# A change to a kernel

A Trainium2 kernel in raw Bass. Each change is traced through the code before it is run; then its result is given, and at the end why.

## The inputs

From the reference program:

~~~python
kernel_name = 'mk_dlrm_tower_d1_rec_r8_3e0854'
~~~

The reference program's inputs, by name, type and shape:

~~~text
dense_ctx: float32 [2048, 16]
ids: int32 [2048, 27]
tbl_0: float32 [1250, 128]
tbl_1: float32 [12500, 128]
tbl_2: float32 [125000, 128]
tbl_3: float32 [1250, 128]
tbl_4: float32 [1000, 128]
tbl_5: float32 [1250, 128]
tbl_6: float32 [12500, 128]
tbl_7: float32 [12500, 128]
tbl_8: float32 [12500, 128]
tbl_9: float32 [1250, 128]
tbl_10: float32 [1250, 128]
tbl_11: float32 [1250, 128]
tbl_12: float32 [1000, 128]
tbl_13: float32 [12500, 128]
tbl_14: float32 [12500, 128]
tbl_15: float32 [1250, 128]
tbl_16: float32 [1000, 128]
tbl_17: float32 [1250, 128]
tbl_18: float32 [12500, 128]
tbl_19: float32 [1000, 128]
tbl_20: float32 [12500, 128]
tbl_21: float32 [1250, 128]
tbl_22: float32 [1000, 128]
tbl_23: float32 [1250, 128]
tbl_24: float32 [1250, 128]
tbl_25: float32 [1000, 128]
tbl_26: float32 [1250, 128]
W_top1: float32 [367, 512]
b_top1: float32 [512]
W_top2: float32 [512, 256]
b_top2: float32 [256]
W_top3: float32 [256, 1]
~~~

## The kernel

This version passes the check below.

~~~python
from contextlib import ExitStack
import concourse.bass as bass
from concourse import mybir
ALU = mybir.AluOpType
ACT = mybir.ActivationFunctionType
F32 = mybir.dt.float32
F32R = mybir.dt.float32r
F16 = mybir.dt.float16
I32 = mybir.dt.int32
P = 128
DMA = 16
SPLIT_ROWS = 125
ONEHOT = (4, 12, 16, 19, 22, 25, 24, 26)
GATHERED = ((0, 1, 4), (5, 1, 4), (9, 1, 3), (13, 1, 3), (17, 3, 3), (18, 3, 2))
def weight_order(F, rows):
    pair = {}
    for i in range(F):
        for j in range(i + 1, F):
            pair[i, j] = len(pair)
    order = [pair[min(i, (i + s) % F), max(i, (i + s) % F)]
             for s in range(F // 2, 0, -1) for i in range(F - 1, -1, -1)]
    return order + list(range(len(pair), rows))
def dlrm_tower(nc, dense_ctx, ids, tables, W1, b1, W2, b2, W3, out):
    batch, F = ids.shape
    D = tables[0].shape[1]
    ND = dense_ctx.shape[1]
    H1, H2 = W1.shape[1], W2.shape[1]
    TILES = batch // P
    UT = 2
    UNITS = TILES // UT
    UB = UT * P
    GROUP = 4
    QP = P // GROUP
    PAIRS = F * (F - 1) // 2
    K1 = -(-(PAIRS + ND) // P)
    C1, C2 = H1 // P, H2 // P
    assert D == P and F <= QP and PAIRS + ND == W1.shape[0] and TILES % UT == 0
    TG = [[f0 + step * n for n in range(count)] for f0, step, count in GATHERED]
    NT = len(TG)
    TH = NT // 2
    assert NT % 2 == 0 and sorted(sum(TG, []) + list(ONEHOT)) == list(range(F))
    slot_of = {f: n for n, f in enumerate(sum(TG, []))}
    NF = len(slot_of)
    NO = len(ONEHOT)
    VR = SPLIT_ROWS
    chunks = [tables[f].shape[0] // VR for f in ONEHOT]
    first_chunk = [sum(chunks[:n]) for n in range(NO)]
    CMAX = max(chunks)
    kinds = sorted(set(chunks))
    RP = NO // 2
    CH = CMAX // 2
    assert all(tables[f].shape[0] % (2 * VR) == 0 and tables[f].shape[0] < 2048 for f in ONEHOT)
    assert NO % 4 == 0 and all(chunks[2 * r] == chunks[2 * r + 1] for r in range(RP))
    SG = 4
    NS = P // GROUP // SG
    S = F // 2
    assert F % 2 and S * F == PAIRS
    BLOCKS = ((0, S + 1, 1, F, 0), (S + 1, F, S + 2, F, 0), (S + 1, F, 0, S, 1))
    DRAM_ROWS = F * (S + 2 * F)
    Z_START = F * F - S * F - (F - 1)
    z_parts = [(c, min(P, PAIRS - c * P)) for c in range(K1)]
    dense_row = PAIRS - (K1 - 1) * P
    assert 0 < dense_row and dense_row + ND <= P
    ZD = DMA * (K1 + 1)
    MS = C1 + C2 + 1
    RELUS = C1 + C2
    def steps(line):
        return [(step[0], int(step[1])) for step in line.split()]
    PHASE_A = steps("T0 O0 G0 G1 G2 T1 G3 G4 O1 G5 T2 G6 G7 O2 C0 T3 O3 C1 O4 T4 O5 C2 T5 O6 Z0 O7 C3")
    PHASE_B = steps("T0 M0 M1 G0 G1 T1 M2 G2 M3 T2 G3 H0 G4 T3 M4 G5 M5 G6 T4 G7 M6 T5 H1")
    FIRST_A = steps("O0 O1 C0 T0 T1 O2 T2 O3 C1 T3 O4 T4 O5 C2 T5 O6 O7 C3")
    FIRST_B = steps("T0 G0 G1 T1 G2 H0 G3 T2 G4 H1 G5 T3 G6 T4 G7 T5")
    every = sorted([("O", h) for h in range(2 * RP)] + [("T", q) for q in range(NT)] * 2 +
                   [("G", s) for s in range(NS)] + [("H", 0), ("H", 1)] +
                   [("C", r) for r in range(RP)])
    assert sorted(FIRST_A + FIRST_B) == every
    assert sorted(PHASE_A + PHASE_B) == sorted(every + [("G", s) for s in range(NS)] +
                                               [("M", m) for m in range(MS)] + [("Z", 0)])
    with ExitStack() as ctx:
        def sb(name, shape, dt=F32):
            return ctx.enter_context(nc.sbuf_tensor(name, shape, dt))
        def bank(name):
            return ctx.enter_context(nc.psum_tensor(name, [P, 4, P], F32))
        def sem(name):
            return ctx.enter_context(nc.semaphore(name))
        ids_sb = sb("ids_sb", [P, TILES, F], I32)
        idx = sb("idx", [P, UT, F], I32)
        idsT = sb("idsT", [NO, TILES, P], F16)
        wide = sb("wide", [P, TILES * P])
        denseT = wide[0:ND, :].rearrange("d (t p) -> d t p", t=TILES)
        y_sb = wide[QP:QP + 1, :].rearrange("o (p t) -> o p t", t=TILES)
        W1_sb = [sb(f"W1_sb{n}", [P, K1, H1], F32R) for n in range(2)]
        W2_sb = [sb(f"W2_sb{n}", [P, C1, H2], F32R) for n in range(2)]
        W3_sb = [sb(f"W3_sb{n}", [P, C2], F32R) for n in range(2)]
        W3_raw = sb("W3_raw", [P, C2])
        b1_sb = sb("b1_sb", [P, C1])
        b2_sb = sb("b2_sb", [P, C2])
        ident = sb("ident", [P, P])
        number = [sb(f"number{c}", [VR, c], I32) for c in kinds]
        numberf = [sb(f"numberf{c}", [VR, c]) for c in kinds]
        high = sb("high", [VR, sum(chunks), D], F32R)
        low = sb("low", [VR, sum(chunks), D], F32R)
        index = sb("index", [VR, NO, UB], F16)
        onehot = [sb(f"onehot{n}", [VR, 2, CH, UB], F32R) for n in range(2)]
        E = sb("E", [P, NF, D])
        ET = sb("ET", [P, UT, P, QP])
        Gs_all = sb("Gs_all", [P, F, P])
        Gs = [Gs_all[P // UT * u:P // UT * u + F, :, :] for u in range(UT)]
        RAW = F // CH
        raw = [Gs_all[0:VR, n * CH:(n + 1) * CH, :] for n in range(RAW)]
        spread_rows = [nc.dram_tensor(f"spread_rows{u}", [DRAM_ROWS, P], F32, kind="Internal").ap() for u in range(UT)]
        ids_rows = nc.dram_tensor("ids_rows", [UNITS, NO * UB], F16, kind="Internal").ap()
        whole = sb("whole", [P, K1 * H1])
        rows = whole[:, 0:TILES * (QP + ND)].rearrange("p (t c) -> p t c", t=TILES)
        W1_raw = whole[:, :].rearrange("p (c n) -> p c n", c=K1)
        W2_raw = whole[:, 0:C1 * H2].rearrange("p (c n) -> p c n", c=C1)
        Z = whole[:, 0:K1 * UB].rearrange("p (c b) -> p c b", c=K1)
        hidden = whole[:, K1 * UB:(K1 + 2) * UB].rearrange("p (n b) -> p n b", n=2)
        Zs = [sb(f"Zs{n}", [P, K1, UB], F32R) for n in range(2)]
        h1 = [sb(f"h1_{n}", [P, C1, UB], F32R) for n in range(2)]
        h2 = [sb(f"h2_{n}", [P, C2, UB], F32R) for n in range(2)]
        psT = [bank(f"psT{n}") for n in range(2)]
        psG = [bank(f"psG{n}") for n in range(2)]
        psO = [bank(f"psO{n}") for n in range(2)]
        psM = [bank(f"psM{n}") for n in range(2)]
        def flat(b):
            return b[:, :, :].rearrange("p a b -> p (a b)")
        def half(b, n):
            return flat(b)[:, n * UB:(n + 1) * UB]
        ids_landed = sem("ids_landed")
        dense_landed = sem("dense_landed")
        bias_landed = sem("bias_landed")
        cleared = sem("cleared")
        ident_ready = sem("ident_ready")
        numbers_made = sem("numbers_made")
        rows_ready = sem("rows_ready")
        raw_landed = [sem(f"raw_landed{n}") for n in range(RAW)]
        high_ready = sem("high_ready")
        low_ready = sem("low_ready")
        W_landed = [sem(f"W{n}_landed") for n in (1, 2, 3)]
        W_high = sem("W_high")
        W_low = sem("W_low")
        idx_ready = sem("idx_ready")
        gathered = [sem(f"gathered{q}") for q in range(NT)]
        slot_free = sem("slot_free")
        rows_t_done = sem("rows_t_done")
        rows_t_dve = sem("rows_t_dve")
        rows_t_act = sem("rows_t_act")
        t_done = sem("t_done")
        et_dve = sem("et_dve")
        et_act = sem("et_act")
        ids_written = sem("ids_written")
        index_landed = sem("index_landed")
        onehot_ready = sem("onehot_ready")
        o_done = sem("o_done")
        o_copied = sem("o_copied")
        g_done = sem("g_done")
        gs_copied = sem("gs_copied")
        rows_landed = [sem(f"rows_landed{u}") for u in range(UT)]
        z_landed = [sem(f"z_landed{u}") for u in range(UT)]
        z_high = sem("z_high")
        z_low = sem("z_low")
        m_done = sem("m_done")
        relu_done = sem("relu_done")
        relu_low = sem("relu_low")
        y_ready = sem("y_ready")
        out_landed = sem("out_landed")
        block = ctx.enter_context(nc.Block())
        def wait_since(eng, semaphore, count):
            if not (isinstance(count, int) and count <= 0):
                eng.wait_ge(semaphore, count)
        row_banks = [psT[0], psT[1], psG[0], psG[1]]
        o_banks = [psO, psM]
        RG = TILES // 4
        assert RG == len(row_banks)
        QUARTERS = 2 * NO
        def quarter(n):
            table = n // 4 * 2 + n % 2
            count = chunks[table] // 2
            return table, n // 2 % 2 * count, count
        def weight_rows(c):
            return min(P, W1.shape[0] - c * P)
        @block.sync
        def _(sp):
            sp.dma_start(ids_sb[:], ids.rearrange("(p t) f -> p t f", t=TILES)).then_inc(ids_landed, DMA)
            def load_quarter(n):
                table, c0, count = quarter(n)
                if n >= RAW:
                    sp.wait_ge(low_ready, n - RAW + 1)
                sp.dma_start(raw[n % RAW][:, 0:count, :],
                             tables[ONEHOT[table]].rearrange("(p c) d -> p c d", p=VR)[:, c0:c0 + count, :])\
                  .then_inc(raw_landed[n % RAW], DMA)
            load_quarter(0)
            sp.dma_start(rows[:, :, QP:], dense_ctx.rearrange("(p t) f -> p t f", t=TILES)).then_inc(dense_landed, DMA)
            for n in range(1, RAW):
                load_quarter(n)
            with nc.allow_non_contiguous_dma("vectors, once"):
                sp.dma_start(W3_raw[:], W3.rearrange("(c p) n -> p (c n)", p=P)).then_inc(W_landed[2], DMA)
                sp.dma_start(b1_sb[:], b1.rearrange("(c p) -> p c", p=P)).then_inc(bias_landed, DMA)
                sp.dma_start(b2_sb[:], b2.rearrange("(c p) -> p c", p=P)).then_inc(bias_landed, DMA)
            def write_ids(g0, g1):
                sp.wait_ge(rows_t_dve, g1)
                t0, t1 = 4 * g0, 4 * g1
                sp.dma_start(ids_rows[t0 // UT:t1 // UT, :].rearrange("i (k b) -> k i b", k=NO),
                             idsT[:, t0:t1, :].rearrange("k (i u) p -> k i (u p)", u=UT)).then_inc(ids_written, DMA)
            def load_index(i, first=False):
                if not first:
                    sp.wait_ge(onehot_ready, 2 * RP * i)
                sp.dma_start(index[:].rearrange("v k b -> v (k b)"),
                             ids_rows[bass.ds(i, 1), :].to_broadcast([VR, NO * UB])).then_inc(index_landed, DMA)
            write_ids(0, 1)
            sp.wait_ge(ids_written, DMA)
            load_index(0, True)
            write_ids(1, RG)
            for n in range(RAW, QUARTERS):
                load_quarter(n)
            sp.wait_ge(rows_t_dve, RG)
            sp.wait_ge(rows_t_act, RG)
            for c in range(K1):
                n = weight_rows(c)
                sp.dma_start(W1_raw[0:n, c, :], W1[c * P:c * P + n, :]).then_inc(W_landed[0], DMA)
            sp.wait_ge(ids_written, 2 * DMA)
            load_index(1)
            sp.wait_ge(W_low, 1)
            sp.dma_start(W2_raw, W2.rearrange("(c p) n -> p c n", p=P)).then_inc(W_landed[1], DMA)
            sp.wait_ge(W_low, 2)
            def scatter_tile(i, u, first):
                t = UT * i + u
                sp.wait_ge(gs_copied, NS * t + NS)
                for i0, i1, j0, j1, wrap in BLOCKS:
                    scratch = spread_rows[u]
                    start = F * F - (j1 - 1 - i0 + wrap * F) * F - i0
                    dst = bass.AP(tensor=scratch.tensor, offset=scratch.offset + start * P,
                                  ap=[[(F - 1) * P, i1 - i0], [F * P, j1 - j0], [1, P]])
                    sp.dma_start(dst, Gs[u][i0:i1, F - j1:F - j0, :]).then_inc(rows_landed[u], DMA)
                if not first:
                    sp.wait_ge(z_low, i)
                sp.dma_start(Z[dense_row:dense_row + ND, K1 - 1, u * P:(u + 1) * P], denseT[:, bass.ts(t, 1), :])\
                  .then_inc(z_landed[u], DMA)
                sp.wait_ge(rows_landed[u], DMA * len(BLOCKS) * (i + 1))
                for c, n in z_parts:
                    start = Z_START + c * P
                    sp.dma_start(Z[0:n, c, u * P:(u + 1) * P], spread_rows[u][start:start + n, :])\
                      .then_inc(z_landed[u], DMA)
            for u in range(UT):
                scatter_tile(0, u, True)
            with sp.Fori(1, UNITS - 1) as i:
                load_index(i + 1)
                for u in range(UT):
                    scatter_tile(i, u, False)
            for u in range(UT):
                scatter_tile(UNITS - 1, u, False)
            sp.wait_ge(y_ready, UNITS)
            sp.dma_start(out.rearrange("b o -> o b"), y_sb.rearrange("o p t -> o (p t)")).then_inc(out_landed, DMA)
            sp.wait_ge(out_landed, DMA)
        @block.gpsimd
        def _(pool):
            def gather_tile(i, u, first):
                t = UT * i + u
                pool.wait_ge(idx_ready, t + 1)
                pool.sem_inc(slot_free, 1)
                for q, group in enumerate(TG):
                    if not first:
                        pool.wait_ge(t_done, NT * (t - 1) + q + 1)
                        pool.sem_inc(slot_free, 1)
                    for f in group:
                        pool.indirect_dma_start(
                            E[:, slot_of[f], :], None, tables[f],
                            bass.IndirectOffsetOnAxis(ap=idx[:, u, f:f + 1], axis=0),
                        ).then_inc(gathered[q], DMA)
            pool.memset(ident[:], 0.0).then_inc(cleared, 1)
            pool.wait_ge(cleared, 1)
            pool.affine_select(out=ident[:], in_=ident[:], compare_op=ALU.not_equal, fill=1.0, base=0,
                               pattern=[[-1, P]], channel_multiplier=1).then_inc(ident_ready, 1)
            for n, c in enumerate(kinds):
                pool.iota(number[n][:], pattern=[[1, c]], base=0, channel_multiplier=c).then_inc(numbers_made, 1)
            gather_tile(0, 0, True)
            gather_tile(0, 1, False)
            with pool.Fori(1, UNITS) as i:
                for u in range(UT):
                    gather_tile(i, u, False)
        @block.tensor
        def _(pe):
            pe.wait_ge(ident_ready, 1)
            pe.wait_ge(rows_ready, 1)
            pe.wait_ge(dense_landed, DMA)
            for g in range(RG):
                for n in range(4):
                    last = pe.transpose(row_banks[g][0:QP + ND, n, :], rows[:, 4 * g + n, :], ident[:])
                last.then_inc(rows_t_done, 1)
            def T(i, u, q, first):
                t = UT * i + u
                pe.wait_ge(gathered[q], DMA * len(TG[q]) * (t + 1))
                if q >= 2 or not first:
                    pe.wait_ge(et_act if q % 2 else et_dve, TH * t + q // 2)
                else:
                    pe.wait_ge(rows_t_dve, RG)
                    pe.wait_ge(rows_t_act, RG)
                for n, f in enumerate(TG[q]):
                    last = pe.transpose(psT[q % 2][:, n, :], E[:, slot_of[f], :], ident[:])
                last.then_inc(t_done, 1)
            def O(i, h, first):
                n = 2 * RP * i + h
                r = h // 2
                banks = o_banks[r % 2]
                pe.wait_ge(onehot_ready, n + 1)
                if first:
                    pe.wait_ge(low_ready, 2 * h + 2)
                if h % 2 == 0:
                    wait_since(pe, o_copied, RP * i + r - 1)
                    if r == 0:
                        wait_since(pe, relu_done, RELUS * (i - 1))
                    if r == 1:
                        wait_since(pe, y_ready, i - 1)
                count = chunks[2 * r] // 2
                for k in range(2):
                    table = 2 * r + k
                    for c in range(count):
                        chunk = first_chunk[table] + count * (h % 2) + c
                        for part in (high, low):
                            last = pe.matmul(half(banks[k], 0), part[:, chunk, :], onehot[h % 2][:, k, c, :],
                                             start=(h % 2 == 0 and c == 0 and part is high),
                                             stop=(h % 2 == 1 and c == count - 1 and part is low))
                last.then_inc(o_done, 1)
            def G(i, u, s, first):
                t = UT * i + u
                if s == 0:
                    pe.wait_ge(et_dve, TH * t + TH)
                    pe.wait_ge(et_act, TH * t + TH)
                    pe.wait_ge(o_copied, RP * i + RP)
                if not (first and s < 2):
                    pe.wait_ge(gs_copied, NS * t + s - 1)
                for m in range(SG):
                    b = GROUP * (s * SG + m)
                    stationary = ET[:, u, b:b + GROUP, :].rearrange("d b f -> d (b f)")
                    moving = ET[:, u, b:b + GROUP, 0:F]
                    last = pe.matmul(flat(psG[s % 2])[:, m * GROUP * F:(m + 1) * GROUP * F],
                                     stationary, moving, start=True, stop=True)
                last.then_inc(g_done, 1)
            def min_units(n):
                return min(n, UNITS) if isinstance(n, int) else n
            def products(out_, weights, values, begins, ends):
                for w, v in ((0, 0), (0, 1), (1, 0)):
                    last = pe.matmul(out_, weights(w), values(v), start=(begins and (w, v) == (0, 0)),
                                     stop=(ends and (w, v) == (1, 0)))
                return last
            def M(i, m, tail=False):
                if m == 0:
                    pe.wait_ge(z_low, i + 1)
                    pe.wait_ge(o_copied, RP * min_units(i + 2) - 1)
                if m >= 2 or tail:
                    pe.wait_ge(relu_done, RELUS * i + m - 1)
                if m < C1:
                    for c in range(K1):
                        n = weight_rows(c)
                        last = products(half(psO[m % 2], 0), lambda w: W1_sb[w][0:n, c, m * P:(m + 1) * P],
                                        lambda v: Zs[v][0:n, c, :], c == 0, c == K1 - 1)
                elif m < C1 + C2:
                    for c in range(C1):
                        if m == C1:
                            pe.wait_ge(relu_low, RELUS * i + c + 1)
                        last = products(half(psO[m % 2], 0), lambda w: W2_sb[w][:, c, (m - C1) * P:(m - C1 + 1) * P],
                                        lambda v: h1[v][:, c, :], c == 0, c == C1 - 1)
                else:
                    pe.wait_ge(o_copied, RP * min_units(i + 2))
                    if tail:
                        pe.wait_ge(y_ready, i)
                    for c in range(C2):
                        pe.wait_ge(relu_low, RELUS * i + C1 + c + 1)
                        last = products(half(psM[0], 0)[0:1, :], lambda w: W3_sb[w][:, c:c + 1],
                                        lambda v: h2[v][:, c, :], c == 0, c == C2 - 1)
                last.then_inc(m_done, 1)
            def unit(i, first=False, last_unit=False):
                for step, n in FIRST_A if first else PHASE_A:
                    if step == "T":
                        T(i, 0, n, first)
                    elif step == "O":
                        O(i, n, first)
                    elif step == "G":
                        G(i - 1, 1, n, False)
                for step, n in FIRST_B if first else PHASE_B:
                    if step == "T":
                        T(i, 1, n, False)
                    elif step == "G":
                        G(i, 0, n, first)
                    elif step == "M" and not last_unit:
                        M(i - 1, n)
            unit(0, first=True)
            pe.wait_ge(W_low, 3)
            unit(1)
            with pe.Fori(2, UNITS - 1) as i:
                unit(i)
            unit(UNITS - 1, last_unit=True)
            for s in range(NS):
                G(UNITS - 1, 1, s, False)
            for i in (UNITS - 2, UNITS - 1):
                for m in range(MS):
                    M(i, m, i == UNITS - 1)
        z_pieces = [(slice(0, K1 - 1), P), (slice(K1 - 1, K1), weight_rows(K1 - 1))]
        weight_parts = [
            [(W1_raw, W1_sb, lambda w, cs=cs, n=n: w[0:n, cs, :]) for cs, n in z_pieces],
            [(W2_raw, W2_sb, lambda w: w[:, :, :])],
            [(W3_raw, W3_sb, lambda w: w[:, :])],
        ]
        def copy_et(eng, copy, i, u, q, first, done):
            t = UT * i + u
            f0, step, count = GATHERED[q]
            eng.wait_ge(t_done, NT * t + q + 1)
            if not first:
                eng.wait_ge(g_done, NS * (t - UT) + NS)
            dst = ET[:, u, :, f0:f0 + step * (count - 1) + 1:step].rearrange("d p f -> d f p")
            copy(dst, psT[q % 2][:, 0:count, :]).then_inc(done, 1)
        def copy_gs(act, i, u, s):
            t = UT * i + u
            if s == 0:
                wait_since(act, rows_landed[u], DMA * len(BLOCKS) * i)
            act.wait_ge(g_done, NS * t + s + 1)
            for g in range(GROUP):
                block = flat(psG[s % 2])[QP * g:QP * g + F, g * F:]
                src = bass.AP(tensor=block.tensor, offset=block.offset + F - 1,
                              ap=[list(block.ap[0]), [GROUP * F, SG], [-1, F]])
                dst = Gs[u][:, :, s * SG * GROUP:(s + 1) * SG * GROUP]\
                    .rearrange("i j (n c) -> i n j c", c=GROUP)[:, :, :, g]
                last = act.copy(dst, src)
            last.then_inc(gs_copied, 1)
        @block.vector
        def _(dve):
            dve.memset(rows[:, :, NO:QP], 0.0)
            dve.wait_ge(ids_landed, DMA)
            for u in range(UT):
                dve.tensor_copy(idx[:, u, :], ids_sb[:, u, :]).then_inc(idx_ready, 1)
            for r in range(RP):
                f0, f1 = ONEHOT[2 * r:2 * r + 2]
                last = dve.tensor_copy(rows[:, :, 2 * r:2 * r + 2], ids_sb[:, :, f0:f1 + 1:f1 - f0])
            last.then_inc(rows_ready, 1)
            dve.memset(ET[:, :, :, F:], 0.0)
            dve.wait_ge(numbers_made, len(kinds))
            for n in range(len(kinds)):
                last = dve.tensor_copy(numberf[n][:], number[n][:])
            last.then_inc(numbers_made, 1)
            for g in range(RG):
                dve.wait_ge(rows_t_done, g + 1)
                dve.tensor_copy(idsT[:, 4 * g:4 * g + 4, :], row_banks[g][0:NO, :, :]).then_inc(rows_t_dve, 1)
            def split_low(n):
                table, c0, count = quarter(n)
                c0 += first_chunk[table]
                dve.wait_ge(high_ready, n + 1)
                dve.tensor_tensor(low[:, c0:c0 + count, :], raw[n % RAW][:, 0:count, :],
                                  high[:, c0:c0 + count, :].bitcast(F32), ALU.subtract).then_inc(low_ready, 1)
            def H(i, h, first=False):
                n = 2 * RP * i + h
                r = h // 2
                dve.wait_ge(index_landed, DMA * i + DMA)
                if not first:
                    dve.wait_ge(o_done, n - 1)
                count = chunks[2 * r] // 2
                numbers = numberf[kinds.index(chunks[2 * r])]
                for c in range(count):
                    v = count * (h % 2) + c
                    last = dve.tensor_scalar(onehot[h % 2][:, :, c, :], index[:, 2 * r:2 * r + 2, :],
                                             numbers[:, v:v + 1], None, ALU.is_equal)
                last.then_inc(onehot_ready, 1)
            def split_weights_low(n):
                for raw_w, parts, shape in weight_parts[n]:
                    dve.wait_ge(W_high, n + 1)
                    last = dve.tensor_tensor(shape(parts[1]), shape(raw_w), shape(parts[0]).bitcast(F32), ALU.subtract)
                last.then_inc(W_low, 1)
            def split_z_low(i):
                dve.wait_ge(z_high, i + 1)
                for cs, n in z_pieces:
                    last = dve.tensor_tensor(Zs[1][0:n, cs, :], Z[0:n, cs, :], Zs[0][0:n, cs, :].bitcast(F32),
                                             ALU.subtract)
                last.then_inc(z_low, 1)
            def hidden_low(i, m):
                h, n = (h1, m) if m < C1 else (h2, m - C1)
                dve.wait_ge(relu_done, RELUS * i + m + 1)
                dve.tensor_tensor(h[1][:, n, :], hidden[:, m % 2, :], h[0][:, n, :].bitcast(F32), ALU.subtract)\
                   .then_inc(relu_low, 1)
            dve.wait_ge(numbers_made, len(kinds) + 1)
            for h in range(2):
                split_low(2 * h)
                split_low(2 * h + 1)
                H(0, h, True)
            def unit(i, first=False, last_unit=False):
                for step, n in FIRST_A if first else PHASE_A:
                    if step == "T" and n % 2 == 0:
                        copy_et(dve, dve.tensor_copy, i, 0, n, first, et_dve)
                    elif step == "T" and n == NT - 1:
                        next_indices(i, 0, last_unit)
                    elif step == "O" and n + 2 < 2 * RP:
                        if first:
                            split_low(2 * n + 4)
                            split_low(2 * n + 5)
                        H(i, n + 2)
                    elif step == "Z":
                        split_z_low(i - 1)
                if first:
                    split_weights_low(0)
                for step, n in FIRST_B if first else PHASE_B:
                    if step == "T" and n % 2 == 0:
                        copy_et(dve, dve.tensor_copy, i, 1, n, first, et_dve)
                    elif step == "T" and n == NT - 1:
                        next_indices(i, 1, last_unit)
                    elif step == "H" and not last_unit:
                        H(i + 1, n)
                    elif step == "M" and not last_unit:
                        if n < RELUS:
                            hidden_low(i - 1, n)
                        else:
                            write_y(i - 1)
                if first:
                    split_weights_low(1)
                    split_weights_low(2)
            def next_indices(i, u, last_unit):
                if not last_unit:
                    dve.wait_ge(t_done, NT * (UT * i + u) + NT)
                    dve.tensor_copy(idx[:, u:u + 1, :], ids_sb[:, bass.ts(UT * (i + 1) + u, 1), :])\
                       .then_inc(idx_ready, 1)
            def write_y(i):
                dve.wait_ge(m_done, MS * i + MS)
                dve.tensor_copy(y_sb[:, :, bass.ds(UT * i, UT)].rearrange("o p t -> o t p"),
                                half(psM[0], 0)[0:1, :].rearrange("o (t p) -> o t p", t=UT)).then_inc(y_ready, 1)
            unit(0, first=True)
            unit(1)
            with dve.Fori(2, UNITS - 1) as i:
                unit(i)
            unit(UNITS - 1, last_unit=True)
            for i in (UNITS - 2, UNITS - 1):
                for m in range(RELUS):
                    hidden_low(i, m)
                if i < UNITS - 1:
                    split_z_low(i + 1)
                write_y(i)
        @block.scalar
        def _(act):
            def split_high(n):
                table, c0, count = quarter(n)
                c0 += first_chunk[table]
                act.wait_ge(raw_landed[n % RAW], DMA * (n // RAW + 1))
                act.copy(high[:, c0:c0 + count, :], raw[n % RAW][:, 0:count, :]).then_inc(high_ready, 1)
            def copy_o(i, r, first):
                act.wait_ge(o_done, 2 * RP * i + 2 * r + 2)
                if not first:
                    act.wait_ge(g_done, NS * UT * i)
                for k in range(2):
                    last = act.copy(ET[:, :, :, ONEHOT[2 * r + k]],
                                    half(o_banks[r % 2][k], 0).rearrange("d (u p) -> d u p", u=UT))
                last.then_inc(o_copied, 1)
            def relu(i, m):
                act.wait_ge(m_done, MS * i + m + 1)
                wait_since(act, relu_low, RELUS * i + m - 1)
                h, n, b = (h1, m, b1_sb) if m < C1 else (h2, m - C1, b2_sb)
                act.activation(h[0][:, n, :], half(psO[m % 2], 0), ACT.Relu, bias=b[:, n:n + 1])
                act.activation(hidden[:, m % 2, :], half(psO[m % 2], 0), ACT.Relu, bias=b[:, n:n + 1]).then_inc(relu_done, 1)
            def split_weights_high(n):
                act.wait_ge(W_landed[n], DMA * (K1 if n == 0 else 1))
                for raw_w, parts, shape in weight_parts[n]:
                    last = act.copy(shape(parts[0]), shape(raw_w))
                last.then_inc(W_high, 1)
            def split_z_high(i):
                for u in range(UT):
                    act.wait_ge(z_landed[u], ZD * i + ZD)
                wait_since(act, m_done, MS * (i - 1) + C1)
                for cs, n in z_pieces:
                    last = act.copy(Zs[0][0:n, cs, :], Z[0:n, cs, :])
                last.then_inc(z_high, 1)
            split_high(0)
            split_high(1)
            for g in range(RG):
                act.wait_ge(rows_t_done, g + 1)
                act.copy(denseT[:, 4 * g:4 * g + 4, :], row_banks[g][QP:QP + ND, :, :]).then_inc(rows_t_act, 1)
            split_high(2)
            split_high(3)
            def unit(i, first=False, last_unit=False):
                for step, n in FIRST_A if first else PHASE_A:
                    if step == "T" and n % 2:
                        copy_et(act, act.copy, i, 0, n, first, et_act)
                    elif step == "O" and first and n + 2 < 2 * RP:
                        split_high(2 * n + 4)
                        split_high(2 * n + 5)
                    elif step == "C":
                        copy_o(i, n, first)
                    elif step == "Z":
                        split_z_high(i - 1)
                    elif step == "G":
                        copy_gs(act, i - 1, 1, n)
                if first:
                    split_weights_high(0)
                for step, n in FIRST_B if first else PHASE_B:
                    if step == "T" and n % 2:
                        copy_et(act, act.copy, i, 1, n, first, et_act)
                    elif step == "G":
                        copy_gs(act, i, 0, n)
                    elif step == "M" and n < RELUS and not last_unit:
                        relu(i - 1, n)
            unit(0, first=True)
            split_weights_high(1)
            split_weights_high(2)
            act.wait_ge(bias_landed, 2 * DMA)
            unit(1)
            with act.Fori(2, UNITS - 1) as i:
                unit(i)
            unit(UNITS - 1, last_unit=True)
            for s in range(NS):
                copy_gs(act, UNITS - 1, 1, s)
            for i in (UNITS - 2, UNITS - 1):
                for m in range(RELUS):
                    relu(i, m)
                if i < UNITS - 1:
                    split_z_high(i + 1)
def kernel(**inputs):
    import numpy as np
    import concourse.bacc as bacc
    from concourse.bass_utils import run_bass_kernel_spmd
    nc = bacc.Bacc("TRN2", target_bir_lowering=False, num_devices=1)
    arrays, aps = {}, {}
    for name, value in inputs.items():
        if name == "W_top1":
            value = np.asarray(value)[weight_order(inputs["ids"].shape[1], value.shape[0])]
        arrays[f"in_{name}"] = np.ascontiguousarray(value)
        a = arrays[f"in_{name}"]
        aps[name] = nc.dram_tensor(f"in_{name}", a.shape, mybir.dt.from_np(a.dtype), kind="ExternalInput").ap()
    batch, features = inputs["ids"].shape
    out = nc.dram_tensor("y_out", (batch, 1), F32, kind="ExternalOutput").ap()
    dlrm_tower(nc, aps["dense_ctx"], aps["ids"], [aps[f"tbl_{f}"] for f in range(features)],
               aps["W_top1"], aps["b_top1"], aps["W_top2"], aps["b_top2"], aps["W_top3"], out)
    result = run_bass_kernel_spmd(nc, [arrays], core_ids=[0])
    return result.results[0]["y_out"]
~~~

## The check

Each version is built for the chip and then run in the instruction-level simulator with its race detector on. The run must end, and the outputs must be finite and agree with the reference within bounds. A version can fail by a data race, a semaphore race, a deadlock, NaN or inf, wrong values, a read of memory that it has not written, or a refusal by the build. The simulator fills memory that was never written with NaN and refuses most reads of bytes that still belong to an earlier tile.

## Change 1, to the kernel above

~~~diff
--- before.py
+++ after.py
@@ -40,6 +40,9 @@
     TH = NT // 2
     assert NT % 2 == 0 and sorted(sum(TG, []) + list(ONEHOT)) == list(range(F))
     slot_of = {f: n for n, f in enumerate(sum(TG, []))}
+    EXTRA = ONEHOT[-2:]
+    for f in EXTRA:
+        slot_of[f] = len(slot_of)
     NF = len(slot_of)
     NO = len(ONEHOT)
     VR = SPLIT_ROWS
@@ -68,12 +71,20 @@
         return [(step[0], int(step[1])) for step in line.split()]
     PHASE_A = steps("T0 O0 G0 G1 G2 T1 G3 G4 O1 G5 T2 G6 G7 O2 C0 T3 O3 C1 O4 T4 O5 C2 T5 O6 Z0 O7 C3")
     PHASE_B = steps("T0 M0 M1 G0 G1 T1 M2 G2 M3 T2 G3 H0 G4 T3 M4 G5 M5 G6 T4 G7 M6 T5 H1")
+    LAST_A = steps("T0 O0 G0 G1 G2 T1 G3 G4 O1 G5 T2 G6 G7 O2 C0 T3 O3 C1 O4 T4 O5 C2 T5 X0")
+    LAST_B = steps("T0 T1 G0 G1 T2 G2 T3 G3 G4 T4 G5 G6 T5 G7 X1")
     FIRST_A = steps("O0 O1 C0 T0 T1 O2 T2 O3 C1 T3 O4 T4 O5 C2 T5 O6 O7 C3")
     FIRST_B = steps("T0 G0 G1 T1 G2 H0 G3 T2 G4 H1 G5 T3 G6 T4 G7 T5")
+    HS = (("H", 0), ("H", 1))
     every = sorted([("O", h) for h in range(2 * RP)] + [("T", q) for q in range(NT)] * 2 +
-                   [("G", s) for s in range(NS)] + [("H", 0), ("H", 1)] +
+                   [("G", s) for s in range(NS)] + list(HS) +
                    [("C", r) for r in range(RP)])
+    TAIL = [(UNITS - 2, m) for m in range(MS - 1)] + [(UNITS - 1, 0), (UNITS - 1, 1), (UNITS - 2, MS - 1)] + \
+           [(UNITS - 1, m) for m in range(2, MS)]
+    SPLIT_BEFORE = (UNITS - 2, RELUS - 1)
     assert sorted(FIRST_A + FIRST_B) == every
+    no_extra = [step for step in every if step not in (("O", 2 * RP - 2), ("O", 2 * RP - 1), ("C", RP - 1)) + HS]
+    assert sorted(LAST_A + LAST_B) == sorted(no_extra + [("G", s) for s in range(NS)] + [("X", 0), ("X", 1)])
     assert sorted(PHASE_A + PHASE_B) == sorted(every + [("G", s) for s in range(NS)] +
                                                [("M", m) for m in range(MS)] + [("Z", 0)])
     with ExitStack() as ctx:
@@ -142,6 +153,9 @@
         W_low = sem("W_low")
         idx_ready = sem("idx_ready")
         gathered = [sem(f"gathered{q}") for q in range(NT)]
+        extra_gathered = sem("extra_gathered")
+        x_done = sem("x_done")
+        x_copied = sem("x_copied")
         slot_free = sem("slot_free")
         rows_t_done = sem("rows_t_done")
         rows_t_dve = sem("rows_t_dve")
@@ -161,6 +175,7 @@
         z_high = sem("z_high")
         z_low = sem("z_low")
         m_done = sem("m_done")
+        y_done = sem("y_done")
         relu_done = sem("relu_done")
         relu_low = sem("relu_low")
         y_ready = sem("y_ready")
@@ -255,7 +270,7 @@
             sp.wait_ge(out_landed, DMA)
         @block.gpsimd
         def _(pool):
-            def gather_tile(i, u, first):
+            def gather_tile(i, u, first, last_unit=False):
                 t = UT * i + u
                 pool.wait_ge(idx_ready, t + 1)
                 pool.sem_inc(slot_free, 1)
@@ -268,6 +283,15 @@
                             E[:, slot_of[f], :], None, tables[f],
                             bass.IndirectOffsetOnAxis(ap=idx[:, u, f:f + 1], axis=0),
                         ).then_inc(gathered[q], DMA)
+                if last_unit:
+                    if u:
+                        pool.wait_ge(x_done, u)
+                        pool.sem_inc(slot_free, 1)
+                    for f in EXTRA:
+                        pool.indirect_dma_start(
+                            E[:, slot_of[f], :], None, tables[f],
+                            bass.IndirectOffsetOnAxis(ap=idx[:, u, f:f + 1], axis=0),
+                        ).then_inc(extra_gathered, DMA)
             pool.memset(ident[:], 0.0).then_inc(cleared, 1)
             pool.wait_ge(cleared, 1)
             pool.affine_select(out=ident[:], in_=ident[:], compare_op=ALU.not_equal, fill=1.0, base=0,
@@ -276,9 +300,11 @@
                 pool.iota(number[n][:], pattern=[[1, c]], base=0, channel_multiplier=c).then_inc(numbers_made, 1)
             gather_tile(0, 0, True)
             gather_tile(0, 1, False)
-            with pool.Fori(1, UNITS) as i:
+            with pool.Fori(1, UNITS - 1) as i:
                 for u in range(UT):
                     gather_tile(i, u, False)
+            for u in range(UT):
+                gather_tile(UNITS - 1, u, False, last_unit=True)
         @block.tensor
         def _(pe):
             pe.wait_ge(ident_ready, 1)
@@ -299,6 +325,12 @@
                 for n, f in enumerate(TG[q]):
                     last = pe.transpose(psT[q % 2][:, n, :], E[:, slot_of[f], :], ident[:])
                 last.then_inc(t_done, 1)
+            def X(u):
+                pe.wait_ge(extra_gathered, DMA * len(EXTRA) * (u + 1))
+                pe.wait_ge(o_copied, RP * (UNITS - 1) + 2)
+                for n, f in enumerate(EXTRA):
+                    last = pe.transpose(psM[u][:, n, :], E[:, slot_of[f], :], ident[:])
+                last.then_inc(x_done, 1)
             def O(i, h, first):
                 n = 2 * RP * i + h
                 r = h // 2
@@ -322,12 +354,16 @@
                                              start=(h % 2 == 0 and c == 0 and part is high),
                                              stop=(h % 2 == 1 and c == count - 1 and part is low))
                 last.then_inc(o_done, 1)
-            def G(i, u, s, first):
+            def G(i, u, s, first=False, last_unit=False):
                 t = UT * i + u
                 if s == 0:
                     pe.wait_ge(et_dve, TH * t + TH)
                     pe.wait_ge(et_act, TH * t + TH)
-                    pe.wait_ge(o_copied, RP * i + RP)
+                    if last_unit:
+                        pe.wait_ge(o_copied, RP * i + RP - 1)
+                        pe.wait_ge(x_copied, u + 1)
+                    else:
+                        pe.wait_ge(o_copied, RP * i + RP)
                 if not (first and s < 2):
                     pe.wait_ge(gs_copied, NS * t + s - 1)
                 for m in range(SG):
@@ -337,8 +373,6 @@
                     last = pe.matmul(flat(psG[s % 2])[:, m * GROUP * F:(m + 1) * GROUP * F],
                                      stationary, moving, start=True, stop=True)
                 last.then_inc(g_done, 1)
-            def min_units(n):
-                return min(n, UNITS) if isinstance(n, int) else n
             def products(out_, weights, values, begins, ends):
                 for w, v in ((0, 0), (0, 1), (1, 0)):
                     last = pe.matmul(out_, weights(w), values(v), start=(begins and (w, v) == (0, 0)),
@@ -347,8 +381,8 @@
             def M(i, m, tail=False):
                 if m == 0:
                     pe.wait_ge(z_low, i + 1)
-                    pe.wait_ge(o_copied, RP * min_units(i + 2) - 1)
-                if m >= 2 or tail:
+                    pe.wait_ge(o_copied, RP * (UNITS if tail else i + 2) - 1)
+                if m >= 2 or (tail and i == UNITS - 1):
                     pe.wait_ge(relu_done, RELUS * i + m - 1)
                 if m < C1:
                     for c in range(K1):
@@ -362,28 +396,34 @@
                         last = products(half(psO[m % 2], 0), lambda w: W2_sb[w][:, c, (m - C1) * P:(m - C1 + 1) * P],
                                         lambda v: h1[v][:, c, :], c == 0, c == C1 - 1)
                 else:
-                    pe.wait_ge(o_copied, RP * min_units(i + 2))
                     if tail:
+                        pe.wait_ge(x_copied, UT)
                         pe.wait_ge(y_ready, i)
+                    else:
+                        pe.wait_ge(o_copied, RP * (i + 2))
                     for c in range(C2):
                         pe.wait_ge(relu_low, RELUS * i + C1 + c + 1)
                         last = products(half(psM[0], 0)[0:1, :], lambda w: W3_sb[w][:, c:c + 1],
                                         lambda v: h2[v][:, c, :], c == 0, c == C2 - 1)
-                last.then_inc(m_done, 1)
+                last.then_inc(m_done if m < RELUS else y_done, 1)
             def unit(i, first=False, last_unit=False):
-                for step, n in FIRST_A if first else PHASE_A:
+                for step, n in FIRST_A if first else LAST_A if last_unit else PHASE_A:
                     if step == "T":
                         T(i, 0, n, first)
+                    elif step == "X":
+                        X(0)
                     elif step == "O":
                         O(i, n, first)
                     elif step == "G":
-                        G(i - 1, 1, n, False)
-                for step, n in FIRST_B if first else PHASE_B:
+                        G(i - 1, 1, n)
+                for step, n in FIRST_B if first else LAST_B if last_unit else PHASE_B:
                     if step == "T":
                         T(i, 1, n, False)
+                    elif step == "X":
+                        X(1)
                     elif step == "G":
-                        G(i, 0, n, first)
-                    elif step == "M" and not last_unit:
+                        G(i, 0, n, first, last_unit)
+                    elif step == "M":
                         M(i - 1, n)
             unit(0, first=True)
             pe.wait_ge(W_low, 3)
@@ -392,10 +432,9 @@
                 unit(i)
             unit(UNITS - 1, last_unit=True)
             for s in range(NS):
-                G(UNITS - 1, 1, s, False)
-            for i in (UNITS - 2, UNITS - 1):
-                for m in range(MS):
-                    M(i, m, i == UNITS - 1)
+                G(UNITS - 1, 1, s, last_unit=True)
+            for i, m in TAIL:
+                M(i, m, tail=True)
         z_pieces = [(slice(0, K1 - 1), P), (slice(K1 - 1, K1), weight_rows(K1 - 1))]
         weight_parts = [
             [(W1_raw, W1_sb, lambda w, cs=cs, n=n: w[0:n, cs, :]) for cs, n in z_pieces],
@@ -482,12 +521,14 @@
                 split_low(2 * h + 1)
                 H(0, h, True)
             def unit(i, first=False, last_unit=False):
-                for step, n in FIRST_A if first else PHASE_A:
+                for step, n in FIRST_A if first else LAST_A if last_unit else PHASE_A:
                     if step == "T" and n % 2 == 0:
                         copy_et(dve, dve.tensor_copy, i, 0, n, first, et_dve)
+                    elif step == "X":
+                        copy_extra(0)
                     elif step == "T" and n == NT - 1:
                         next_indices(i, 0, last_unit)
-                    elif step == "O" and n + 2 < 2 * RP:
+                    elif step == "O" and n + 2 < 2 * RP - 2 * last_unit:
                         if first:
                             split_low(2 * n + 4)
                             split_low(2 * n + 5)
@@ -496,14 +537,16 @@
                         split_z_low(i - 1)
                 if first:
                     split_weights_low(0)
-                for step, n in FIRST_B if first else PHASE_B:
+                for step, n in FIRST_B if first else LAST_B if last_unit else PHASE_B:
                     if step == "T" and n % 2 == 0:
                         copy_et(dve, dve.tensor_copy, i, 1, n, first, et_dve)
+                    elif step == "X":
+                        copy_extra(1)
                     elif step == "T" and n == NT - 1:
                         next_indices(i, 1, last_unit)
-                    elif step == "H" and not last_unit:
+                    elif step == "H":
                         H(i + 1, n)
-                    elif step == "M" and not last_unit:
+                    elif step == "M":
                         if n < RELUS:
                             hidden_low(i - 1, n)
                         else:
@@ -511,13 +554,19 @@
                 if first:
                     split_weights_low(1)
                     split_weights_low(2)
+            def copy_extra(u):
+                dve.wait_ge(x_done, u + 1)
+                dve.wait_ge(g_done, NS * UT * (UNITS - 1))
+                f0, f1 = EXTRA
+                dve.tensor_copy(ET[:, u, :, f0:f1 + 1:f1 - f0].rearrange("d p f -> d f p"), psM[u][:, 0:2, :])\
+                   .then_inc(x_copied, 1)
             def next_indices(i, u, last_unit):
                 if not last_unit:
                     dve.wait_ge(t_done, NT * (UT * i + u) + NT)
                     dve.tensor_copy(idx[:, u:u + 1, :], ids_sb[:, bass.ts(UT * (i + 1) + u, 1), :])\
                        .then_inc(idx_ready, 1)
             def write_y(i):
-                dve.wait_ge(m_done, MS * i + MS)
+                dve.wait_ge(y_done, i + 1)
                 dve.tensor_copy(y_sb[:, :, bass.ds(UT * i, UT)].rearrange("o p t -> o t p"),
                                 half(psM[0], 0)[0:1, :].rearrange("o (t p) -> o t p", t=UT)).then_inc(y_ready, 1)
             unit(0, first=True)
@@ -525,12 +574,14 @@
             with dve.Fori(2, UNITS - 1) as i:
                 unit(i)
             unit(UNITS - 1, last_unit=True)
-            for i in (UNITS - 2, UNITS - 1):
-                for m in range(RELUS):
+            split_z_low(UNITS - 2)
+            for i, m in TAIL:
+                if (i, m) == SPLIT_BEFORE:
+                    split_z_low(UNITS - 1)
+                if m < RELUS:
                     hidden_low(i, m)
-                if i < UNITS - 1:
-                    split_z_low(i + 1)
-                write_y(i)
+                else:
+                    write_y(i)
         @block.scalar
         def _(act):
             def split_high(n):
@@ -547,7 +598,7 @@
                                     half(o_banks[r % 2][k], 0).rearrange("d (u p) -> d u p", u=UT))
                 last.then_inc(o_copied, 1)
             def relu(i, m):
-                act.wait_ge(m_done, MS * i + m + 1)
+                act.wait_ge(m_done, RELUS * i + m + 1)
                 wait_since(act, relu_low, RELUS * i + m - 1)
                 h, n, b = (h1, m, b1_sb) if m < C1 else (h2, m - C1, b2_sb)
                 act.activation(h[0][:, n, :], half(psO[m % 2], 0), ACT.Relu, bias=b[:, n:n + 1])
@@ -560,7 +611,7 @@
             def split_z_high(i):
                 for u in range(UT):
                     act.wait_ge(z_landed[u], ZD * i + ZD)
-                wait_since(act, m_done, MS * (i - 1) + C1)
+                wait_since(act, m_done, RELUS * (i - 1) + C1)
                 for cs, n in z_pieces:
                     last = act.copy(Zs[0][0:n, cs, :], Z[0:n, cs, :])
                 last.then_inc(z_high, 1)
@@ -572,7 +623,7 @@
             split_high(2)
             split_high(3)
             def unit(i, first=False, last_unit=False):
-                for step, n in FIRST_A if first else PHASE_A:
+                for step, n in FIRST_A if first else LAST_A if last_unit else PHASE_A:
                     if step == "T" and n % 2:
                         copy_et(act, act.copy, i, 0, n, first, et_act)
                     elif step == "O" and first and n + 2 < 2 * RP:
@@ -586,12 +637,12 @@
                         copy_gs(act, i - 1, 1, n)
                 if first:
                     split_weights_high(0)
-                for step, n in FIRST_B if first else PHASE_B:
+                for step, n in FIRST_B if first else LAST_B if last_unit else PHASE_B:
                     if step == "T" and n % 2:
                         copy_et(act, act.copy, i, 1, n, first, et_act)
                     elif step == "G":
                         copy_gs(act, i, 0, n)
-                    elif step == "M" and n < RELUS and not last_unit:
+                    elif step == "M" and n < RELUS:
                         relu(i - 1, n)
             unit(0, first=True)
             split_weights_high(1)
@@ -603,11 +654,12 @@
             unit(UNITS - 1, last_unit=True)
             for s in range(NS):
                 copy_gs(act, UNITS - 1, 1, s)
-            for i in (UNITS - 2, UNITS - 1):
-                for m in range(RELUS):
+            split_z_high(UNITS - 2)
+            for i, m in TAIL:
+                if (i, m) == SPLIT_BEFORE:
+                    split_z_high(UNITS - 1)
+                if m < RELUS:
                     relu(i, m)
-                if i < UNITS - 1:
-                    split_z_high(i + 1)
 def kernel(**inputs):
     import numpy as np
     import concourse.bacc as bacc
~~~

### Trace

1. The hunks, in order.
 - EXTRA = ONEHOT[-2:] = (24, 26) takes E slots 19 and 20, so NF goes 19→21.
 - LAST_A, LAST_B, TAIL, SPLIT_BEFORE and the assert on LAST_A + LAST_B are new.
 - Semaphores extra_gathered, x_done, x_copied and y_done are new.
 - The pool peels unit 7 and adds extra gathers.
 - PE gains X(u) on psM[u]; G and M get changed waits; m_done now counts only m < RELUS, y_done the rest.
 - DVE gains copy_extra, drops H6/H7 in the last unit, and moves split_z_low(6).
 - ACT rescales its m_done waits and moves split_z_high(6).

2. Constants. RG = TILES//4 = 4 gives TILES = 16, UNITS = 8. NO = 8, RP = 4, NT = 6, TH = 3, NS = 8. PHASE_B has M0..M6, so MS = 7 and RELUS = 6. Below, C1 = 4 and C2 = 2 are taken, which fits H1 and H2 as multiples of 128; the waits use the names throughout. K1 = 3, because F = 27 gives 351 pairs and the dense rows must fit the last piece.

3. Do the asserts hold? LAST_A has T0-5, O0-5, G0-7, C0-2, X0; LAST_B has T0-5, G0-7, X1. `no_extra` drops O6, O7, C3, H0, H1 from `every`; `+ HS` binds before `not in`. The lists match.

4. Space. E grows by 2·128·4 = 1024 bytes per partition. The whole sum is not formed here; the growth is small.

5. Pool, unit 7. gather_tile(7,0) ends with the two u=0 gathers into slots 19 and 20, which have no earlier user. idx[:,0] was covered by `idx_ready, t + 1` = 15. The copy into idx takes all F columns, so 24 and 26 are present, and next_indices is silent in unit 7, so nothing overwrites them. For u=1, `pool.wait_ge(x_done, u)` asks for 1, so X(0) has read both slots. Can the shared extra_gathered be met early? X(0) needs 32, the total of the only two DMAs then issued; the next two start after x_done = 1, and X(1) needs 64. Full totals, as the Trainium skill's DMA page requires for landed data.

6. X and psM. X(0) waits `o_copied` ≥ 4·7+2 = 30, which is C1 of unit 7, the last ACT read of psM since O6/O7 are gone. The earlier y read from psM[0] is closed by O2's `y_ready, i - 1` = 6; LAST_B holds no M step, so M(5,6) is the last one before it. X writes columns 0..255 of one bank each, within a bank. DVE reading psM[0] while X(1) writes psM[1] touches different banks, and the PSUM page's collision rule is per bank and quadrant.

7. copy_extra. ET[:, u, :, 24:27:2] rearranged is [128,2,128], matching psM[u][:, 0:2, :], with order 24 then 26 as transposed. It has one PSUM input and an SBUF output, legal on VectorE. Could G(6,·) still read ET? `g_done, NS * UT * (UNITS - 1)` = 112 covers tiles 0..13. ACT's C3 of unit 6 wrote the same columns; G waited for o_copied 28 before raising g_done, so that write is ordered too.

8. G(7,u). It waits o_copied ≥ 31 and x_copied ≥ u+1. Unit 7 has C0..C2, total 28+3 = 31: reachable. G(7,0) in LAST_B needs x_copied 1, which DVE issues at the end of LAST_A, after only t, x and g waits met in LAST_A. G(7,1) follows X1. G(6,1) in LAST_A keeps o_copied 28.

9. One-hot in unit 7. DVE does H(7,0), H(7,1) in unit 6, then n+2 < 6 gives H 2..5. onehot_ready ends at 62; O5 needs 56+6 = 62. load_index(7) needs 56. copy_o(7,2) needs o_done 62, the final value.

10. Moved Z. Is there a cycle between SP and the late split? SP's scatter_tile(7,0) waits z_low 7, now raised after unit 7 on DVE. ACT reaches split_z_high(6) after copy_gs(7,1,·), which needs rows_landed[1] = 48·7 from scatter(6,1). That scatter needs z_low 6, from unit 6. No loop. split_z_high(6) asks m_done ≥ 6·5+4 = 34, meaning M(5,3).

11. Tail on PE: M(6,0..5), M(7,0), M(7,1), M(6,6), M(7,2..6). M(6,0) waits o_copied 31, so psO is free of C2; psO's M(5) relus were covered by O0's relu_done 36. M(7,0) waits relu_done 41 = relu(6,4), last reader of psO[0]; M(7,1) waits 42 = relu(6,5) on psO[1]. M(7,2) waits 43.

12. Does deferring M(6,6) let h2 be overwritten? relu(7,4) waits m_done 42+5 = 47, M(7,4), which PE finishes after M(6,6), as matmuls complete in program order. h1 chunk 0: relu(7,0) waits 43, after M(6,5). hidden: relu(7,0) waits relu_low 41 = hidden_low(6,4). M(6,6) waits relu_low 41 and 42, x_copied 2 and y_ready 6; M(7,6) waits y_ready 7.

13. Split of unit 7. ACT does relu(6,0..4), split_z_high(7) with m_done ≥ 40 (M(6,3)), then relu(6,5). DVE mirrors: hidden_low(6,0..4), split_z_low(7), hidden_low(6,5), hidden_low(7,0), (7,1), write_y(6). PE meanwhile runs M(6,5) on relu_done 40 and needs z_low 8 for M(7,0). z_landed 64·8 comes from scatter(7), with gs_copied 128 and z_low 7 already met. write_y(6) waits y_done 7, raised after M(7,1), which needs nothing from DVE beyond z_low 8 and relus already ordered. No cycle.

14. Leftover counts. Every m_done wait was rescaled: relu, split_z_high; write_y went to y_done i+1. In non-tail M6, `RP * (i + 2)` with i replaced by i−1 gives all copies of the running unit, as wanted. The removed min_units has no user left; the tail uses UNITS.

15. Weighing. No fault met. The riskiest accesses are X(u) into psM and the late M(6,6) into psM[0]; `pe.wait_ge(o_copied, RP * (UNITS - 1) + 2)` closes the first and `pe.wait_ge(x_copied, UT)` the second. The unformed space total is the residual doubt. The forecast is that the version passes.

Verdict before the run: it passes the check (chance of passing: 88 in 100).

### Result

The version failed with a data race.

~~~text
RaceCondition: Single-core race (core 0)
WRITE(spread_rows0) without proper synchronization with prior op READ(spread_rows0) that updates z_landed0 to 416, but this WRITE only waited on z_landed0 >= 384. Both are SDMA packets (numbered per (queue, engine) ring, over the whole run, in the order their producers registered them): prior is packets on HWDGE queue of SP (qSPDynamicHW) engines 0,1,2,3,4,5,6,7,8,9,10,11,12,13,14,15 (#123 on engine 0); current is packets on HWDGE queue of SP (qSPDynamicHW) engines 0,1,2,3,4,5,6,7,8,9,10,11,12,13 (#133 on engine 0): the two DMAs spray these bytes over their engines differently (or the simulato [cut]
Prior Instruction I-155 :  SP DMACopy wait:S[rows_landed0]>=R[SP_tmp_152] out=[dt.float32@whole_set:[[1536, 128], [1, 128]]] in=[dt.float32@spread_rows0_set+45056:[[128, 128], [1, 128]]] queue=qSPDynamicHW mode=Copy oob_is_err=True cce_op=AluOpType.bypass single_packet=False ant_dge_precooked=True  update:S[z_landed0]+=16
Current Instruction I-183 :  SP DMACopy wait:S[gs_copied]>=120 out=[dt.float32@spread_rows0_set+3456:[[3328, 14], [3456, 26], [1, 128]]] in=[dt.float32@Gs_all_set:[[3456, 14], [128, 26], [1, 128]]] queue=qSPDynamicHW mode=Copy oob_is_err=True cce_op=AluOpType.bypass single_packet=False ant_dge_precooked=True  update:S[rows_landed0]+=16
~~~

## Trying a fix

The WRITE is scatter_tile(7, 0)'s first scratch DMA, after gs_copied 8·14 + 8 = 120. The prior READ is scatter_tile(6, 0)'s c = 0 load from row 352: z_landed0 goes 384, 400 (dense), 416. The cut text concerns engine spread. The wait of 384 comes from split_z_high(5). Formerly ACT ran split_z_high(6), waiting for 448, at Z0 before copy_gs(7, 0, ·), so gs_copied 120 implied that the reads had ended. LAST_A has no Z0 and the call now follows unit 7. The dense load's z_low wait comes after the scratch writes. A repair can wait for 64·i on z_landed[u] before scatter i writes its scratch. SP can do so directly, keeping the late split. scatter_tile(7, 1) is already covered by z_low 7; the same line serves both.

~~~diff
--- before.py
+++ after.py
@@ -243,4 +243,5 @@
                 t = UT * i + u
                 sp.wait_ge(gs_copied, NS * t + NS)
+                wait_since(sp, z_landed[u], ZD * i)
                 for i0, i1, j0, j1, wrap in BLOCKS:
                     scratch = spread_rows[u]
~~~

For unit 7 the new wait asks 448, the full total of every earlier Z load, so the scratch reads have ended before the rewrite. Those DMAs were issued earlier by SP, so no cycle arises. Later z_landed increments follow this wait, and those of unit 7 also follow ACT's wait for 448 through z_low 7. No space is added. The remaining risk is another ordering lost with the moved split or in the tail; none was found in a recount. Chance of passing: 87 in 100.

The patched version passed the check.

The pass confirms that the added wait orders each scratch rewrite after the earlier Z loads; the patched version was not run on a chip. It cures the fault and keeps the late split. Only `scatter_tile(7, 0)` lacked this order: in units 1 to 6, and for u = 1, the line repeats order already there. The wait could stand in the peeled last unit alone. No part of the change is given up.

## Why change 1 failed

The rule is from the Trainium skill's DMA page: nothing orders DMAs across the 16 engines, so issue on one queue does not hold a write behind an earlier read that is spread differently. Before the change, ACT's in-order steps, Z0 first and the Gs copies after it, carried the completion of the reads to SP. The hazard is therefore real in principle. A unit of work separates the two DMAs, so actual corruption on a chip is unclear (not run).

The trace in hindsight. Step 10 went wrong. It took up the moved split with "Is there a cycle between SP and the late split?" and closed on "No loop". It checked the move for deadlock only and never listed what the removed early `act.wait_ge(z_landed[u], ZD * i + ZD)` had protected. It also cited "scatter_tile(7,0) waits z_low 7" without noting that this line comes after the loop over BLOCKS has issued its writes.

No step visited reuse of `spread_rows[u]`, one DRAM buffer per u for every unit. Reading `scatter_tile` for i = 7 would have shown its first write guarded by `gs_copied` alone, and following that back on ACT through LAST_A would have shown no z_landed wait on the way. The patched version puts that wait on SP, ahead of the writes.

Step 13's "gs_copied 128 and z_low 7 already met" holds at that point of the tail, but it again settles only that the run can go on, not when the scratch may be rewritten. Step 8's "after only t, x and g waits" is incomplete, since DVE also runs H(7,2) to H(7,5) in LAST_A, with waits on index_landed and o_done; this did not cause the failure. Step 15's "No fault met" falls with step 10.

To carry over. When a step with a wait is moved later on one engine, list every buffer whose reuse rested on that wait through a later semaphore of that engine, DRAM scratch between DMAs of one queue included. Issue on one queue does not replace the wait when the packets that touch the same bytes are on different engines. For a read or a write after an earlier write, it does not replace the wait even on one engine.
